# A change to a kernel

A Trainium2 kernel in raw Bass. Each change is traced through the code before it is run; then its result is given, and at the end why.

## The kernel

This version passes the check below. Parts that the changes do not touch are left out, as marked.

~~~python
from contextlib import ExitStack
import concourse.bass as bass
from concourse import mybir
FP = mybir.dt.float32
I32 = mybir.dt.int32
BF = mybir.dt.bfloat16
ALU = mybir.AluOpType
ACT = mybir.ActivationFunctionType
AX = mybir.AxisListType
P = 128
N_NODES, F, HEADS, N_EDGES, HID = 3125, 512, 4, 50000, 256
C = F // HEADS
# ... lines 13 to 15 left out
BT = 8
G = 4
EC = -(-N_EDGES // (P * G)) * G
# ... lines 19 to 24 left out
PAIRS_USED = -(-N_EDGES // P) + NT
TILES = -(-PAIRS_USED // (4 * BT)) * 4 * BT
TILES_PAD = TILES + 3 * BT
# ... lines 28 to 30 left out
ROWS_T = SLOTS // SPAN
# ... lines 32 to 34 left out
REC, REC_SRC = 8, 4
R_LOCAL, R_OTHER, R_W, R_DST, R_EA = 0, 1, 2, 3, 4
R_HEAD, R_ROW = 1, 3
LAG = 4
T_NODES, T_NEED, T_PLACE, T_DONE = 0, 32, 64, 96
# ... lines 40 to 49 left out
    def __init__(self, eng, sem, base=0):
        self.eng, self.sem, self.base, self.n = eng, sem, base, 0
# ... lines 52 to 71 left out
def edge_steps(eng, begin, step):
    begin()
    with eng.Fori(0, TILES // BT // 4) as i:
# ... lines 75 to 83 left out
def registers(nc, engine, table, row, j, low, high, n=BT):
    _, values = nc.values_load_multi_w_load_instructions(
        table[row:row + 1, bass.ds(j, n)], engines=[engine], min_val=low, max_val=high,
        skip_runtime_bounds_check_because="the numbers are clamped, or counts of tiles and pairs")
    return values
def at_least_one(eng, held, values):
    for to, value in zip(held, values):
        eng.reg_alu(to, value, 1, op=ALU.max)
    return held
def node_tiles(nc, engine, table, j):
    return registers(nc, engine, table, T_NODES, j, 0, NT)
class Scope:
# ... lines 96 to 99 left out
    def __exit__(self, *exc):
        if self.sems and exc[0] is None:
# ... lines 102 to 108 left out
    def sem(self, name):
        self.sems.append(self.nc.alloc_semaphore(f"{self.name}_{name}"))
        return self.sems[-1]
# ... lines 112 to 116 left out
        sem = self.sems[self.used % n]
# ... lines 118 to 123 left out
        for i, sem in enumerate(self.sems[:self.used]):
            eng.wait_ge(sem, (self.used - i + n - 1) // n * 16)
def scatter_by_src(nc, s, first, groups, records, slots, table):
# ... lines 127 to 129 left out
    def program(pool):
        def group(g, h, again):
# ... lines 132 to 135 left out
            pool.tensor_copy(rec[:, h, :, :], col(records, at, SC_EACH)).then_inc(staged, 1)
            pool.wait_ge(staged, g + (h + 1))
            pool.sem_inc(issued, 1)
# ... lines 139 to 151 left out
def front(nc, k, w, inp, h_table, by_dst, node_rows, by_src, low_rows, src_records, src_slots):
    with Scope(nc, "fr") as s:
# ... lines 154 to 160 left out
        records, edge_logit = s.sb("records", [P, EC, REC]), s.sb("edge_logit", [P, EC, HEADS])
# ... lines 162 to 188 left out
        turned_rows, turned, hot_copied, had_ready, had_high, had_low = (
            s.sem(n) for n in ("turned_rows", "turned", "hot_copied", "had_ready", "had_high", "had_low"))
# ... lines 191 to 205 left out
        with Scope(nc, "f1") as one:
# ... lines 207 to 228 left out
            with nc.Block() as block:
                @block.sync
                def _(sp):
# ... lines 232 to 238 left out
                    sp.dma_start(records[:, :, :].rearrange("p c f -> p (c f)"), inp["edges"]).then_inc(have["edges"], 16)
# ... lines 240 to 350 left out
                def _(act):
# ... lines 352 to 354 left out
                    def scale(n):
# ... lines 356 to 359 left out
                        act.activation(to, records[:, :, R_EA + a], ACT.Copy, scale=v_edge[:, a, hd:hd + 1]).then_inc(scaled, 1)
# ... lines 361 to 368 left out
                    for t in range(NT):
# ... lines 370 to 374 left out
                        if t == 12:
# ... lines 376 to 378 left out
                            act.copy(records[:, :, R_LOCAL], dst[:, :])
                            act.copy(records[:, :, R_DST], dst[:, :])
                            act.copy(records[:, :, R_OTHER], src[:, :])
                            act.copy(src_records[:, :, R_W], records[:, :, R_W])
# ... lines 383 to 393 left out
                def _(dve):
# ... lines 395 to 409 left out
                    dve.sem_inc(consts, 1)
# ... lines 411 to 417 left out
                    for i in range(EC // HOT_COLS):
# ... lines 419 to 434 left out
                        if i == 2:
                            dve.wait_ge(have["edges"], 16)
                            dve.tensor_reduce(ea_sum[:, :], records[:, :, R_EA:R_EA + 4].rearrange("p c f -> p f c"), AX.X,
# ... lines 438 to 492 left out
        with Scope(nc, "f2") as two:
# ... lines 494 to 504 left out
            with nc.Block() as block:
# ... lines 506 to 526 left out
                def _(pool):
                    scatter_nodes(pool, range(NODES_FIRST, NT))
                    for g in range(GROUPS):
                        here = slice(g * G, (g + 1) * G)
                        pool.wait_ge(logit_summed, g + 1)
                        pool.tensor_tensor(records[:, here, R_EA:R_EA + HEADS], src_logit[:, g % 4, :, :],
# ... lines 533 to 537 left out
                        for j in range(g * G, (g + 1) * G):
                            sem = lanes.next(pool)
                            pool.indirect_dma_start(by_dst, bass.IndirectOffsetOnAxis(dst_slots[:, j:j + 1], 0),
                                                    records[:, j, :], None).then_inc(sem, 16)
                    lanes.end(pool)
                @block.tensor
                def _(pe):
                    def turn(g):
# ... lines 546 to 551 left out
                        last.then_inc(turned, 1)
# ... lines 553 to 625 left out
                def _(act):
                    def copy_hot(g):
                        act.wait_ge(turned, g + 1)
# ... lines 629 to 648 left out
                def _(dve):
                    c = Chain(dve, own2)
                    def turn_rows(g):
# ... lines 652 to 654 left out
                        if g >= 4:
                            dve.wait_ge(slot_sum, g - 3)
                            dve.wait_ge(looked_up, g - 3)
                            dve.wait_ge(turned, g - 3)
# ... lines 659 to 719 left out
class PairTable:
    def __init__(self, k, s, w, key, table, banks, marks, need, place):
        self.k, self.w, self.here, self.table = k, w, slice(key, key + 1), table
        self.banks, self.marks, self.need, self.place = banks, marks, need, place
        self.marked, self.summed, self.needed, self.told, self.placing = (
            s.sem("pt_" + n) for n in ("marked", "summed", "needed", "told", "placing"))
    def mark(self, dve):
        at, pair = self.k.columns[0:NT, :], self.w.pair
        upto, some, less, late = (pair[:, i, self.here] for i in range(4))
        dve.tensor_scalar(self.marks[0][:, 0:TILES], at[:, 0:TILES], upto, None, ALU.is_ge)
        dve.tensor_scalar(self.marks[1][:, 0:TILES], at[:, 0:TILES], upto, less, ALU.is_ge, ALU.mult)
        dve.tensor_scalar(self.marks[2][:, 0:EC], at[:, 0:EC], late, some, ALU.is_ge, ALU.mult).then_inc(self.marked, 1)
    def sums(self, pe):
        pe.wait_ge(self.marked, 1)
        for i, width, first in ((1, TILES, 1), (0, TILES, None), (2, EC, 2 * BT + 1 - LAG)):
            last = pe.matmul(self.banks[i][:, 0:width], self.k.ones[0:NT, :], self.marks[i][:, 0:width],
                             start=True, stop=first is None)
            if first is not None:
                last = pe.matmul(self.banks[i][:, 0:width], self.k.ones[0:1, :], self.k.columns[0:1, first:first + width],
                                 start=False, stop=True)
            last.then_inc(self.summed, 1)
        ends = self.banks[2][0:1, EC:EC + NT]
        pe.matmul(ends, self.w.pair[:, 0, self.here], self.k.ident[0:NT, 0:NT], start=True, stop=False, skip_group_check=True)
        pe.matmul(ends, self.k.ones[0:1, 0:1], self.k.columns[0:1, 2 * BT:2 * BT + 1].broadcast_to([1, NT]),
                  start=False, stop=True, skip_group_check=True).then_inc(self.summed, 1)
    def needs(self, dve):
        dve.wait_ge(self.summed, 1)
        dve.tensor_scalar(self.need, self.banks[1][0:ROWS_T, 0:TILES], float(EC), None, ALU.min).then_inc(self.needed, 1)
    def rows(self, act):
        act.wait_ge(self.needed, 1)
        act.copy(self.table[T_NEED:T_NEED + 1, 0:TILES], self.need[T_NEED:T_NEED + 1, :])
        act.wait_ge(self.summed, 4)
        act.copy(self.table[0:1, T_ENDS:T_ENDS + NT], self.banks[2][0:1, EC:EC + NT])
        act.copy(self.table[T_NODES:T_NODES + 1, 0:TILES], self.banks[0][T_NODES:T_NODES + 1, 0:TILES])
        act.copy(self.table[T_DONE:T_DONE + 1, 0:EC], self.banks[2][T_DONE:T_DONE + 1, 0:EC]).then_inc(self.told, 1)
    def places(self, dve):
# ... lines 756 to 758 left out
        return dve.tensor_scalar(self.table[T_PLACE:T_PLACE + 1, 0:TILES], self.place, BT - 1, None, ALU.bitwise_and)
def attention_weights(nc, k, w, by_dst, node_rows, rec, att, acc, dst_table, background):
    R, LAST = ROWS_T, SPAN - 1
    with Scope(nc, "mx") as s:
# ... lines 763 to 769 left out
        passed, minus = s.sb("passed", [NT, TILES]), s.sb("minus", [NT, P])
        base, sel = s.sb("base", [P, SPAN // P]), s.sb("sel", [R, SPAN // P, TILES])
# ... lines 772 to 787 left out
        above_ready, below_ready, exped, turned, evicted = (s.sem(n) for n in (
            "above_ready", "below_ready", "exped", "turned", "evicted"))
# ... lines 790 to 792 left out
        pairs = PairTable(k, s, w, 0, dst_table, (p_tab, p_ends, p_carry), (passed, high[0:NT, 0, :], high[0:NT, 1, :]),
                          most[:, 0, 0:TILES], most[T_PLACE:T_PLACE + 1, 1, 0:TILES].bitcast(I32))
# ... lines 795 to 798 left out
        with nc.Block() as block:
# ... lines 800 to 806 left out
            def _(pool):
                pool.memset(rec[:, TILES:TILES_PAD, R_HEAD:R_W + 1], 0.0)
                pool.memset(rec[:, TILES:TILES_PAD, R_LOCAL], -1.0).then_inc(filled, 1)
                scatters(pool)
            @block.tensor
            def _(pe):
# ... lines 813 to 824 left out
                def turn(c):
# ... lines 826 to 828 left out
                    last.then_inc(turned, 1)
                def spread(c, channel, counts):
                    free(c)
                    for i in range(SPAN // P):
                        last = pe.matmul(p_t[c % 4][:, 0:TILES], channel[:, i * P:(i + 1) * P], sel[:, i, :],
                                         start=(i == 0), stop=(i == SPAN // P - 1 and not counts))
                    if counts:
                        last = pe.matmul(p_t[c % 4][:, 0:TILES], minus[:, :], passed[:, :], start=False, stop=True)
                    last.then_inc(turned, 1)
                pe.wait_ge(numbered, 1)
                pe.matmul(p_tab[0:NT, 0:2], k.before[0:NT, 0:NT], number[:, :], start=True, stop=True).then_inc(ranked, 1)
                pairs.sums(pe)
# ... lines 841 to 874 left out
            def _(act):
                def evict(c, to, at):
                    act.wait_ge(turned, c + 1)
                    return act.copy(tiles(to, at), turned_rows(c))
                pairs.rows(act)
                evict(0, rec[:, 0:EC, :].bitcast(I32), R_ROW).then_inc(evicted_act, 1)
                evict(1, own_att, HEADS).then_inc(evicted_act, 1)
                act.wait_ge(turned, 3)
                act.copy(rec[:, 0:TILES, R_LOCAL], p_t[2][:, 0:TILES]).then_inc(evicted_act, 1)
                act.wait_ge(turned, 4)
                act.copy(rec[:, 0:TILES, R_W], p_t[3][:, 0:TILES]).then_inc(evicted_act, 1)
# ... lines 886 to 898 left out
            def _(dve):
# ... lines 900 to 916 left out
                dve.tensor_scalar(w.pair[:, 3, :], whole_f[:, 0, :], float(LAG), None, ALU.add)
# ... lines 918 to 925 left out
                pairs.mark(dve)
# ... lines 927 to 934 left out
                pairs.needs(dve)
                dve.wait_ge(pairs.needed, 1)
                selection(dve, k, sel, base, pairs.need, R).then_inc(chosen, 1)
# ... lines 938 to 948 left out
                pairs.places(dve)
# ... lines 950 to 971 left out
                dve.wait_ge(turned, EARLY + 1)
                dve.tensor_copy(tiles(own_att, 0), turned_rows(EARLY)).then_inc(evicted_dve, 1)
                dve.wait_ge(turned, EARLY + 2)
                dve.tensor_copy(rec[:, 0:TILES, R_HEAD], p_t[(EARLY + 1) % 4][:, 0:TILES]).then_inc(evicted_dve, 1)
                for h in range(1, HEADS):
                    dve.wait_ge(turned, EARLY + h + 2)
                    dve.tensor_copy(tiles(own_att, h), turned_rows(EARLY + 1 + h)).then_inc(evicted_dve, 1)
def attention_sums(nc, k, rec, att, pairs, h_table, acc, h_all):
    RING, HOTS, HALVES = 4, 4, EC // BT
    U, WIDE = 2 * BT, F - C + ATT
    with Scope(nc, "at") as s:
# ... lines 983 to 986 left out
        gathered = [s.sem(f"gathered{n}") for n in range(BT)]
        granted, indexed, freed = s.sem("granted"), s.sem("indexed"), s.sem("freed")
        hot_ready, first_ready = s.sem("hot_ready"), s.sem("first_ready")
        weighed, summed, added = (s.sem(n) for n in ("weighed", "summed", "added"))
        held = s.sem("held")
# ... lines 992 to 997 left out
        with nc.Block() as block:
            @block.sync
            def _(sp):
                for i in range(5):
                    sp.dma_start(h_all[:, i * 5:(i + 1) * 5, :],
                                 h_table.rearrange("(t p) f -> p t f", p=P)[:, i * 5:(i + 1) * 5, :]).then_inc(held, 16)
                sp.wait_ge(held, 80)
            @block.gpsimd
            def _(pool):
                def half(g, h, more):
                    pool.wait_ge(indexed, g + (h + 1))
                    for n in range(BT):
                        pool.wait_ge(freed, g * BT + (h * BT + n + 1))
                        pool.sem_inc(granted, 1)
                        pool.indirect_dma_start(
                            rows[:, n, 0:F], None, h_table,
                            bass.IndirectOffsetOnAxis(index[:, h, n:n + 1], 0)).then_inc(gathered[n], 16)
                halves(pool, half)
            @block.scalar
            def _(act):
                least = [act.alloc_register(f"{s.name}_done{n}") for n in range(BT)]
                def stage(g, h):
                    act.copy(index[:, h % 2, :], col(other, g * BT + h * BT, BT)).then_inc(indexed, 1)
                def give(g, h, n):
                    act.copy(rows[:, n:n + LAG, F:F + ATT], att[:, bass.ds(g * BT + (h * BT + n + 1), LAG), 0:ATT])
                def half(g, h, more):
                    done = at_least_one(act, least, registers(nc, mybir.EngineType.Activation, pairs, T_DONE,
                                                              g * BT + h * BT, 1, TILES + 2 * BT))
                    for n in range(BT):
                        if n == 2 and more:
                            stage(g, h + 1)
                        act.wait_ge(gathered[n], g * 16 + (h + 1) * 16)
                        act.wait_ge(summed, done[n])
                        act.sem_inc(freed, 1)
                        if n % LAG == LAG - 1 and (more or n + 1 < BT):
# ... lines 1033 to 1038 left out
                act.sem_inc(freed, BT - LAG)
# ... lines 1040 to 1043 left out
            def _(pe):
                pe.sem_inc(summed, 2 * BT)
                pe.sem_inc(added, RING)
                least = [pe.alloc_register(f"{s.name}_need{n}") for n in range(BT // 2)]
                with pe.Fori(0, TILES // U) as i:
                    at = i * U
                    for r in range(U):
                        n, matrix = r % BT, r % (2 * HOTS)
                        if n == 0:
                            place = registers(nc, mybir.EngineType.PE, pairs, T_PLACE, at + r, 0, BT - 1)
                            need = at_least_one(pe, least, registers(nc, mybir.EngineType.PE, pairs, T_NEED,
                                                                     at + r, 1, EC)[1::2])
                        if r % HOTS == 0:
                            pe.wait_ge(hot_ready, i * (U // HOTS) + (r // HOTS + 1))
# ... lines 1058 to 1063 left out
                        pe.matmul(part[r % RING][:, F - C:F], hot_first[:, matrix, :],
                                  rows[:, bass.ds(place[n], 1), 0:C].rearrange("p o f -> p (o f)"),
                                  start=True, stop=True).then_inc(summed, 1)
            @block.vector
            def _(dve):
                def mark(j, n):
                    dve.tensor_tensor(hot[:, n:n + HOTS, :], k.columns[:, 0:P].unsqueeze(1).broadcast_to([P, HOTS, P]),
                                      rec[:, bass.ds(j, HOTS), R_LOCAL].unsqueeze(2).broadcast_to([P, HOTS, P]),
                                      ALU.is_equal).then_inc(hot_ready, 1)
# ... lines 1073 to 1077 left out
                dve.wait_ge(hot_ready, 1)
                weigh_first(0, 0)
                with dve.Fori(0, TILES // U) as i:
                    at = i * U
                    for r in range(U):
                        n = r % BT
                        if n == 0:
                            tile = node_tiles(nc, mybir.EngineType.DVE, pairs, at + r)
                        if r % HOTS == 0:
                            dve.wait_ge(summed, at + (r + 2 * BT))
                            mark(at + (r + HOTS), (r + HOTS) % (2 * HOTS))
                        if r % HOTS == 2:
                            dve.wait_ge(hot_ready, i * (U // HOTS) + (r // HOTS + 2))
                            weigh_first(at + (r - 2 + HOTS), (r - 2 + HOTS) % (2 * HOTS))
                        dve.wait_ge(summed, at + (r + 2 * BT + 1))
# ... lines 1093 to 1095 left out
def batch_norm(nc, k, w, inp, acc, h_all, background):
    with Scope(nc, "bn") as s:
# ... lines 1098 to 1103 left out
        loaded, own, ready, summed, centred = (s.sem(n) for n in ("loaded", "own", "ready", "summed", "centred"))
# ... lines 1105 to 1107 left out
        with nc.Block() as block:
# ... lines 1109 to 1113 left out
            def _(pe):
# ... lines 1115 to 1118 left out
                last.then_inc(summed, 1)
# ... lines 1120 to 1144 left out
            def _(dve):
# ... lines 1146 to 1174 left out
                dve.wait_ge(summed, 1)
# ... lines 1176 to 1182 left out
                dve.wait_ge(loaded, 16)
                dve.tensor_tensor(w.bn_scale[:, :], std[:, :], gamma[:, :], ALU.mult)
class Records:
    def __init__(self, k, s, source, rec, pairs, banks, sel):
        self.k, self.source, self.rec, self.pairs = k, source, rec, pairs
        self.zt = s.sb("zt", [ROWS_T, SPAN, REC_SRC])
        self.numbers, self.minus = s.sb("numbers", [T_NEED + 1, TILES_PAD]), s.sb("minus", [1, P])
        self.base, self.sel = s.sb("base", [P, SPAN // P]), sel
        self.p_need, self.p_row, self.p_weight, self.p_local = banks
        self.loaded, self.told, self.spread, self.chosen, self.turned, self.filled, self.rowed, self.copied = (s.sem(n) for n in (
            "loaded", "told", "spread", "chosen", "turned", "filled", "rowed", "copied"))
    def load(self, sp):
        sp.dma_start(self.zt[:, :, :].rearrange("p r f -> p (r f)"),
                     self.source[0:SLOTS, :].rearrange("(p r) f -> p (r f)", p=ROWS_T)).then_inc(self.loaded, 16)
    def fill(self, pool):
        pool.memset(self.rec[:, TILES:TILES_PAD, R_LOCAL], -1.0).then_inc(self.filled, 1)
    def choose(self, dve):
        dve.memset(self.minus[:, :], -float(P))
        dve.scalar_tensor_tensor(self.base[:, :], self.k.pf[:, 0:SPAN // P], float(SPAN // P),
                                 self.k.columns[:, 1:1 + SPAN // P], ALU.mult, ALU.add)
        for row in (T_NODES, T_NEED):
            last = dve.tensor_copy(self.numbers[row:row + 1, 0:TILES], self.pairs[row:row + 1, 0:TILES])
        last.then_inc(self.told, 1)
        dve.wait_ge(self.told, 1)
        dve.wait_ge(self.spread, 1)
        selection(dve, self.k, self.sel, self.base, self.p_need[0:ROWS_T, 0:TILES], ROWS_T).then_inc(self.chosen, 1)
    def turn(self, pe):
        numbers, ident = self.numbers, self.k.ident[0:ROWS_T, 0:ROWS_T]
        pe.wait_ge(self.told, 1)
        pe.matmul(self.p_need[:, 0:TILES], self.k.ones[T_NEED:T_NEED + 1, :], numbers[T_NEED:T_NEED + 1, 0:TILES],
                  start=True, stop=True).then_inc(self.spread, 1)
        pe.wait_ge(self.loaded, 16)
        for i in range(SPAN // P):
            last = pe.transpose(self.p_row[:, i * ROWS_T:(i + 1) * ROWS_T], self.zt[:, i * P:(i + 1) * P, R_OTHER], ident)
        last.then_inc(self.turned, 1)
        pe.wait_ge(self.chosen, 1)
        for i in range(SPAN // P):
            last = pe.matmul(self.p_weight[:, 0:TILES], self.zt[:, i * P:(i + 1) * P, R_W], self.sel[:, i, :],
                             start=(i == 0), stop=(i == SPAN // P - 1))
        last.then_inc(self.turned, 1)
        for i in range(SPAN // P):
            pe.matmul(self.p_local[:, 0:TILES], self.zt[:, i * P:(i + 1) * P, R_LOCAL], self.sel[:, i, :],
                      start=(i == 0), stop=False)
        pe.matmul(self.p_local[:, 0:TILES], self.minus[:, :], numbers[T_NODES:T_NODES + 1, 0:TILES],
                  start=False, stop=True).then_inc(self.turned, 1)
    def tiles(self, bank):
        return bank[:, 0:SPAN // P * ROWS_T].rearrange("p (i r) -> p i r", i=SPAN // P)
    def rows(self, act):
        act.wait_ge(self.turned, 1)
        act.copy(self.rec[:, 0:EC, R_ROW].bitcast(I32).rearrange("p (r i) -> p i r", i=SPAN // P),
                 self.tiles(self.p_row)).then_inc(self.rowed, 1)
        act.wait_ge(self.rowed, 1)
    def others(self, act):
        act.wait_ge(self.turned, 2)
        act.copy(self.rec[:, 0:TILES, R_W], self.p_weight[:, 0:TILES])
        act.wait_ge(self.turned, 3)
        act.copy(self.rec[:, 0:TILES, R_LOCAL], self.p_local[:, 0:TILES]).then_inc(self.copied, 1)
        act.wait_ge(self.copied, 1)
    def known(self, dve):
        dve.wait_ge(self.filled, 1)
        dve.wait_ge(self.copied, 1)
class OwnPart:
    def __init__(self, s, weight, bias, part):
        self.weight, self.bias, self.part = weight, bias, part
        self.bank = s.ctx.enter_context(s.nc.psum_tensor(f"{s.name}_own", [P, 2, F], FP))
        self.multiplied, self.taken = s.sem("own_multiplied"), s.sem("own_taken")
    def multiply(self, pe, t):
        pe.wait_ge(self.taken, t + 1)
        for i in range(F // P):
            last = pe.matmul(self.bank[:, t % 2, :], self.part[:, t, i * P:(i + 1) * P], self.weight[:, i, :],
                             start=(i == 0), stop=(i == F // P - 1))
        last.then_inc(self.multiplied, 1)
    def take(self, dve, t):
        dve.wait_ge(self.multiplied, t + 1)
        dve.tensor_tensor(self.part[:, t, :], self.bank[:, t % 2, :], self.bias[:, :], ALU.add).then_inc(self.taken, 1)
def aggregate(nc, k, name, rec, pairs, table, width, acc, fetch=(), source=None, first=None, beside=None):
    RING = 16 if source is None else 8
    with Scope(nc, name) as s:
        rows = s.sb("rows", [P, BT, width])
        hot = s.sb("hot", [P, RING, P])
# ... lines 1263 to 1270 stand in the diff
        records = None
        if source is not None:
            banks = [s.ps(f"pt{i}", [P, F]) for i in range(4)]
            records = Records(k, s, source, rec, pairs, banks, rows[0:ROWS_T, BT - LAG:BT, 0:TILES])
        other = rec[:, :, :].bitcast(I32)
        if beside is not None:
            own = OwnPart(s, *beside)
        with nc.Block() as block:
            @block.sync
            def _(sp):
                if records is not None:
# ... lines 1282 to 1298 stand in the diff
            def _(pool):
# ... lines 1300 to 1309 stand in the diff
                def open_bank(t):
                    here = part[:, t % BANKS, 0:width]
                    begin = act.activation(here, zero, ACT.Copy, scale=0.0) if first is None else act.copy(here, first[:, t, 0:width])
                    begin.then_inc(opened if t else opened_first, 1)
                if records is not None:
                    records.rows(act)
                    records.others(act)
                held = [act.alloc_register(f"{s.name}_ends{n}") for n in range(BT)]
                act.wait_ge(blanked, 1)
                for t in range(BANKS):
                    open_bank(t)
                for t in range(NT):
                    n = t % BT
                    if n == 0:
                        ends = at_least_one(act, held, registers(nc, mybir.EngineType.Activation, pairs, 0, T_ENDS + t, 1,
                                                                 TILES + 2 * BT, min(BT, NT - t)))
                    if t:
                        act.wait_ge(opened, t)
                    act.wait_ge(summed, ends[n])
                    act.copy(acc[:, t, 0:width], part[:, t % BANKS, 0:width]).then_inc(evicted, 1)
                    if t + BANKS < NT:
                        act.wait_ge(evicted, t + 1)
                        open_bank(t + BANKS)
                act.wait_ge(evicted, NT)
                act.sem_inc(opened, 1)
            @block.vector
            def _(dve):
                dve.memset(blank[:, :], 0.0).then_inc(blank_made, 1)
                if records is not None:
                    records.choose(dve)
                    records.known(dve)
                for j in range(TILES):
                    if j >= RING and j % 4 == 0:
                        dve.wait_ge(summed, 2 * BT + j - RING + 4)
                    dve.tensor_scalar(hot[:, j % RING, :], k.columns[:, 0:P], rec[:, j, R_LOCAL:R_LOCAL + 1],
                                      rec[:, j, R_W:R_W + 1], ALU.is_equal, ALU.mult).then_inc(hot_ready, 1)
                    if beside is not None and j % (2 * BT) == 2 * BT - 1 and j // (2 * BT) < NT:
                        own.take(dve, j // (2 * BT))
            @block.tensor
            def _(pe):
                if records is not None:
                    records.turn(pe)
                pe.wait_ge(blank_made, 1)
                for b in range(BANKS):
                    last = pe.matmul(part[:, b, :], k.ones[0:1, :], blank[:, :], start=True, stop=True, skip_group_check=True)
                last.then_inc(blanked, 1)
                pe.wait_ge(opened_first, 1)
                pe.wait_ge(opened, BANKS - 1)
                pe.sem_inc(summed, 2 * BT)
                held = [pe.alloc_register(f"{s.name}_need{n}") for n in range(BT // 2)]
                turn = [pe.alloc_register(f"{s.name}_turn{n}") for n in range(BT)]
                def body(i, h):
                    g = i * 2
                    at = g * BT + h * BT
                    place = registers(nc, mybir.EngineType.PE, pairs, T_PLACE, at, 0, BT - 1)
                    need = at_least_one(pe, held, registers(nc, mybir.EngineType.PE, pairs, T_NEED, at, 1, EC)[1::2])
                    tile = node_tiles(nc, mybir.EngineType.PE, pairs, at)
                    at_least_one(pe, turn, tile)
                    for n in range(BT):
                        u = h * BT + n
                        if n % 4 == 0:
                            pe.wait_ge(hot_ready, g * BT + (u + 4))
                        if n % 2 == 0:
                            pe.wait_ge(arrived, need[n // 2])
                        pe.wait_ge(opened, turn[n])
                        pe.matmul(part[:, bass.ds(tile[n] % BANKS, 1), 0:width].rearrange("p o f -> p (o f)"), hot[:, u % RING, :],
                                  rows[:, bass.ds(place[n], 1), :].rearrange("p o f -> p (o f)"),
                                  start=False, stop=True, skip_group_check=True).then_inc(summed, 1)
                if beside is not None:
                    pe.sem_inc(own.taken, 2)
                    for i in range(TILES // BT // 2):
                        body(i, 0)
                        if i < NT:
                            own.multiply(pe, i)
                        body(i, 1)
                else:
                    with pe.Fori(0, TILES // BT // 2) as i:
                        body(i, 0)
                        body(i, 1)
def node_pass(nc, k, s, norm, y, out, loads, read_in, finish, roots, background, weight, place, table, acc, begin=None, late=None):
# ... lines 1390 to 1392 left out
    done = [s.sem(f"done{i}") for i in parts]
# ... lines 1394 to 1397 left out
    with nc.Block() as block:
        @block.sync
        def _(sp):
            for sem in [applied, kept] + done:
                sp.sem_inc(sem, 4)
            def load(t, q):
                sp.wait_ge(done[read_in], t + 1)
# ... lines 1405 to 1413 left out
        def _(dve):
            def part(i):
                def run(t, q):
# ... lines 1417 to 1423 left out
                    finish[i][0](dve, c, t, q).then_inc(done[i], 1)
# ... lines 1425 to 1429 left out
            if begin is not None:
                begin(dve)
            in_turn(dve, *((part(i), -i) for i in parts), *([] if late is None else [(after, -lag - 2)]))
        @block.tensor
        def _(pe):
            product.begin(pe)
            in_turn(pe, (lambda t, q: product.turn(pe, t, q), 0), (lambda t, q: product.multiply(pe, t, q), -1),
                    unroll=place is not None)
        @block.scalar
        def _(act):
            def root(i):
                def run(t, q):
                    act.wait_ge(done[i], t + 5)
                    roots[i](act, q).then_inc(rooted[i], 1)
                return run
            def apply(t, q):
                act.wait_ge(done[-1], t + 5)
                product.slot_free(act, t)
                if late is not None:
# ... lines 1449 to 1454 left out
class FollowUp:
    def __init__(self, k, s, width, weight, source, made, offset, depth=F, place=None):
        self.k, self.weight, self.source, self.made, self.offset = k, weight, source, made, offset
        self.depth, self.place = depth, place
        if place is None:
# ... lines 1460 to 1463 left out
        self.turned, self.copied, self.multiplied, self.used = (
            s.sem("fu_" + n) for n in ("turned", "copied", "multiplied", "used"))
    def begin(self, pe):
        for sem, n in ((self.turned, 4), (self.used, 4), (self.copied, 2), (self.multiplied, 2)):
            pe.sem_inc(sem, n)
    def slot_free(self, eng, t):
        eng.wait_ge(self.turned, t + 1)
        eng.wait_ge(self.used, t + 1)
    def turn(self, pe, t, q):
# ... lines 1473 to 1476 left out
        last.then_inc(self.turned, 1)
    def copy(self, act, t, q):
        act.wait_ge(self.turned, t + 5)
        act.wait_ge(self.multiplied, t + 1)
        act.copy(self.place(t, q), self.p_t[q % 2][:, :]).then_inc(self.copied, 1)
    def multiply(self, pe, t, q):
        turned = self.place(t, q)
        pe.wait_ge(self.copied, t + 3)
        pe.wait_ge(self.used, t + 3)
        for i in range(self.depth // P):
            last = pe.matmul(self.banks[q % 2][:, :], turned[:, i * P:(i + 1) * P],
# ... lines 1488 to 1492 left out
class Norm:
# ... lines 1494 to 1499 left out
    def moments(self, dve, c, y, q):
        c.run(dve.bn_stats(self.st[:, q, :], y))
        dve.sem_inc(self.passed, 1)
# ... lines 1503 to 1513 left out
def gat_output(nc, k, w, inp, x0, x1, table, acc, src_table, background):
    with Scope(nc, "n1") as s:
# ... lines 1516 to 1525 left out
        marks, need = s.sb("marks", [NT, 3, TILES]), s.sb("need", [ROWS_T, TILES])
        pairs = PairTable(k, s, w, 1, src_table, [s.ps(f"p_tab{i}", [P, F]) for i in range(3)],
                          [marks[:, i, :] for i in range(3)], need[:, :], s.sb("place", [P, TILES], I32)[T_PLACE:T_PLACE + 1, :])
        with nc.Block() as block:
            @block.sync
            def _(sp):
                sp.dma_start(beta[:, :], inp["beta"].partition_broadcast(P)).then_inc(constant, 16)
                sp.dma_start(w1[:, :, :], inp["W1"].rearrange("(t p) n -> p t n", p=P)).then_inc(constant, 16)
                for sem in (added, applied):
                    sp.sem_inc(sem, 4)
                for q in range(4):
                    sp.sem_inc(stored[q], 16)
# ... lines 1538 to 1552 left out
            def _(pe):
                product.begin(pe)
                pairs.sums(pe)
# ... lines 1556 to 1558 left out
            def _(dve):
                pairs.mark(dve)
                pairs.needs(dve)
                pairs.places(dve)
# ... lines 1563 to 1579 left out
            def _(act):
# ... lines 1581 to 1594 left out
                pairs.rows(act)
                in_turn(act, (root, 0), (apply, -1), (scale, -2), (lambda t, q: product.copy(act, t, q), -3), (take, -4))
def gcn_hidden(nc, k, w, b1, w2, table, acc, background):
    with Scope(nc, "n2") as s:
# ... lines 1599 to 1601 left out
        with nc.Block() as block:
# ... lines 1603 to 1615 left out
            def _(dve):
# ... lines 1617 to 1619 left out
                def relu(t, q):
                    dve.wait_ge(biased, t + 1)
                    dve.wait_ge(product.turned, t + 1)
# ... lines 1623 to 1629 left out
def gcn_output(nc, k, w, b2, w_neigh, w_self, b_self, b_neigh, x1, turned, table, acc, background):
    with Scope(nc, "n3") as s:
# ... lines 1632 to 1655 left out
        node_pass(nc, k, s, norm, y, out, lambda t, q: [(x[:, q, :], rows_of(x1, t))], 1,
                  [(product, 2 + norm.MOMENTS), (add, 3 + norm.MOMENTS), (norm.factors, norm.FACTORS)],
                  [root, norm.root], background(s), w_neigh,
                  lambda t, q: turned[:, bass.ds(t, 1), :].rearrange("p o f -> p (o f)"), table, acc, with_own_row)
# ... lines 1660 to 1672 left out
def conv_output(nc, k, result, acc):
    with Scope(nc, "n5") as s:
# ... lines 1675 to 1679 left out
        with nc.Block() as block:
            @block.sync
            def _(sp):
                sp.sem_inc(applied, 4)
                for q in range(4):
                    sp.sem_inc(stored[q], 16)
# ... lines 1686 to 1712 left out
def build(nc, inp, result):
# ... lines 1714 to 1723 left out
    with Scope(nc, "k") as held:
        k, w = Held(), Held()
        k.ident, k.before = held.sb("ident", [P, P]), held.sb("before", [P, P])
        k.ident_b, k.shift, k.pf = held.sb("ident_b", [P, P], BF), held.sb("shift", [P, P]), held.sb("pf", [P, P])
        k.ones, k.last_rows = held.sb("ones", [P, P]), held.sb("last_rows", [P, P])
        k.columns = held.sb("columns", [P, TILES_PAD])
        k.eps_ln, k.eps_bn = held.sb("eps_ln", [P, 1]), held.sb("eps_bn", [P, 1])
        w.node_logit = held.sb("node_logit", [P, NT * 2 * HEADS])
        w.node_rec, w.node_row = held.sb("node_rec", [P, NT, REC]), held.sb("node_row", [P, NT], I32)
        w.bn_scale = held.sb("bn_scale", [P, F])
        w.dinv, w.rdeg = held.sb("dinv", [P, NT]), held.sb("rdeg", [P, NT])
        dst_pairs, src_pairs = (held.sb(n, [P, TILES_PAD + NT], I32) for n in ("dst_pairs", "src_pairs"))
        w.counts, w.starts = held.sb("counts", [NT, 2]), held.sb("starts", [NT, 2])
        w.pair = held.sb("pair", [NT, 4, 2])
        src_records, src_slots = held.sb("src_records", [P, EC, REC_SRC]), held.sb("src_slots", [P, EC], I32)
        front(nc, k, w, inp, h_table, by_dst, node_rows, by_src, low_rows, src_records, src_slots)
        rec = held.sb("rec", [P, TILES_PAD, REC_SRC])
        acc = held.sb("acc", [P, NT + 1, ACCW])
# ... lines 1742 to 1795 left out
def laid_out(np, a):
# ... lines 1797 to 1809 left out
    def turned(name):
        return np.ascontiguousarray(np.asarray(a[name]).T)
    return {
# ... lines 1813 to 1817 left out
        "W_self_t": turned("L2_gnn_W_self"), "b_self": flat("L2_gnn_b_self"),
        "W_neigh_t": turned("L2_gnn_W_neigh"), "b_neigh": flat("L2_gnn_b_neigh"),
        "W3": rows("L3_gnn_weight"), "b3": flat("L3_gnn_bias"),
    }
~~~

## The check

Each version is built for the chip and then run in the instruction-level simulator with its race detector on. The run must end, and the outputs must be finite and agree with the reference within bounds. A version can fail by a data race, a semaphore race, a deadlock, NaN or inf, wrong values, a read of memory that it has not written, or a refusal by the build. The simulator fills memory that was never written with NaN and refuses most reads of bytes that still belong to an earlier tile.

## Change 1, to the kernel above

~~~diff
--- before.py
+++ after.py
@@ -1263,8 +1263,7 @@
         blank = s.sb("blank", [1, F])
         part = s.ctx.enter_context(nc.psum_tensor(f"{name}_part", [P, BANKS, F], FP))
         gathered = [s.sem(f"gathered{n}") for n in range(BT)]
-        arrived, freed = s.sem("arrived"), s.sem("freed")
-        hot_ready, summed = s.sem("hot_ready"), s.sem("summed")
+        arrived, hot_ready, summed = (s.sem(n) for n in ("arrived", "hot_ready", "summed"))
         blank_made, blanked, opened_first, opened, evicted = (
             s.sem(n) for n in ("blank_made", "blanked", "opened_first", "opened", "evicted"))
         fetched = s.sem("fetched")
@@ -1282,17 +1281,9 @@
                     records.load(sp)
                 for to, of in fetch:
                     sp.dma_start(to, of).then_inc(fetched, 16)
-                held = [sp.alloc_register(f"{s.name}_done{n}") for n in range(BT)]
-                sp.sem_inc(freed, BT - LAG)
                 for e in range(EC):
-                    n = e % BT
-                    if n == 0:
-                        done = at_least_one(sp, held, registers(nc, mybir.EngineType.SP, pairs, T_DONE, e, 1,
-                                                                TILES + 2 * BT))
-                    sp.wait_ge(gathered[n], (e // BT + 1) * 16)
+                    sp.wait_ge(gathered[e % BT], (e // BT + 1) * 16)
                     sp.sem_inc(arrived, 1)
-                    sp.wait_ge(summed, done[n])
-                    sp.sem_inc(freed, 1)
                 if fetch:
                     sp.wait_ge(fetched, 16 * len(fetch))
             @block.gpsimd
@@ -1300,10 +1291,15 @@
                 if records is not None:
                     records.fill(pool)
                     pool.wait_ge(records.rowed, 1)
+                held = [[pool.alloc_register(f"{s.name}_done{h}{n}") for n in range(BT)] for h in range(2)]
                 for e in range(EC):
-                    pool.wait_ge(freed, e + 1)
+                    if e >= BT:
+                        pool.wait_ge(summed, held[e // BT % 2][e % BT])
                     pool.indirect_dma_start(rows[:, e % BT, :], None, table,
                                             bass.IndirectOffsetOnAxis(other[:, e, R_ROW:R_ROW + 1], 0)).then_inc(gathered[e % BT], 16)
+                    if e % BT == BT - LAG and e + LAG < EC:
+                        at_least_one(pool, held[(e + LAG) // BT % 2],
+                                     registers(nc, mybir.EngineType.Pool, pairs, T_DONE, e, 1, TILES + 2 * BT))
             @block.scalar
             def _(act):
                 zero = k.ones[:, 0:1].broadcast_to([P, width])
~~~

### Trace

1. The diff, hunk by hunk.
 - Hunk 1 drops semaphore `freed` from `aggregate`; `arrived`, `hot_ready` and `summed` remain.
 - Hunk 2 (sync engine) drops `held`, `sp.sem_inc(freed, BT - LAG)`, the T_DONE loads, `sp.wait_ge(summed, done[n])` and `sp.sem_inc(freed, 1)`. The `gathered` wait and the `arrived` increment stay.
 - Hunk 3 (Pool) adds 2x8 registers, replaces `pool.wait_ge(freed, e + 1)` by a wait on `summed` for `e >= BT` only, and loads eight T_DONE entries at each `e % 8 == 4`. The buffer guarded is `rows`, [P, 8, width].

2. Constants. EC = ceil(50000/512)*4 = 98*4 = 392, which is 49 blocks of 8. BT = 8 and LAG = 4. NT is not printed; 3125 nodes in tiles of 128 give 25, so PAIRS_USED = 391 + 25 = 416 and TILES = 416.

3. What does T_DONE[e] mean? In `sums`, bank 2 takes `columns` from `2 * BT + 1 - LAG` = 13, so it holds e + 13 plus marks that start at `late`, and `late` includes `float(LAG)`. With c = e - 4 the base is c + 17, that is 2*BT + c + 1. So T_DONE[e] is the value of `summed` once column e - 4 has been consumed. T_DONE[0..3] have bases 13 to 16, which the initial `pe.sem_inc(summed, 2 * BT)` meets.

4. Are the new register indices right? At e = 4, (4+4)//8%2 = 1, so `held[1]` takes T_DONE[4..11], covering columns 0..7. At e = 8, `held[1][0]` = T_DONE[4], column 0, the previous user of slot 0. At e = 15, `held[1][7]` = T_DONE[11], column 7. At e = 12, `held[0]` is filled for e = 16..23 while e = 13..15 still read `held[1]`. Middle trip e = 200: loaded at e = 196 from T_DONE[196], column 192, slot 0. Last: e = 380 loads T_DONE[380..387] for e = 384..391; e = 388 fails `e + LAG < EC`. From e = 8 on the indices are exact.

5. Can `gathered[n]` be raised for the next trip while sync still waits on the earlier one? Pool's e = 8 waits for column 0's matmuls. Those matmuls waited on `arrived` at their `need`, and the raise of `arrived` follows sync's wait `sp.wait_ge(gathered[e % BT], (e // BT + 1) * 16)`. The odd `need` taken by `[1::2]` is the later of its pair. The DMA's 16 is therefore seen before the next one on that semaphore is issued, and the counter cannot run ahead.

6. Could it deadlock? In its loop sync now waits only for gathers. Pool waits for `summed` of a column eight back. PE waits for `arrived`, `hot_ready` and `opened`. A matmul for column c needs gather c, which needs column c - 8. No cycle appears; the sync engine no longer holds `arrived` back on `summed`.

7. Are the new operands legal? Register loads with `mybir.EngineType.Pool` read an SBUF int32 table row, bounded by 1 and TILES + 16. The table was complete before `aggregate` as its other users require. Sixteen held registers plus eight loaded ones compare with PE's 4 + 8 + 8 + 8 + 8 in `body`. The allocator is not shown, and nothing printed objects.

8. What did the removed waits order for the first block, e = 0..7? Old code: `freed` starts at 4, so e = 0..3 go at once. For e = 4, `freed >= 5` needs sync to finish its e = 0 trip, including `sp.wait_ge(summed, done[0])` with done[0] at least 13. `summed` rises from 0 first at `pe.sem_inc(summed, 2 * BT)`, which stands after `records.turn(pe)`, `blanked`, and `pe.wait_ge(opened_first, 1)`. So the old gathers into slots 4..7 were issued only after PE was past `records.turn`. The new `if e >= BT` leaves e = 4..7 without any wait.

9. Does anything else live in slots 4..7 at that time? `records = Records(k, s, source, rec, pairs, banks, rows[0:ROWS_T, BT - LAG:BT, 0:TILES])`. The last argument becomes `self.sel`, so `sel` is exactly slots 4, 5, 6, 7 of `rows`, first TILES = 416 elements. `choose` writes it with `selection(dve, ..., self.sel, ...)`, and `turn` reads it as `self.sel[:, i, :]` in the `p_weight` and `p_local` matmuls.

10. Does `pool.wait_ge(records.rowed, 1)` close that? `rowed` is raised by `rows(act)` after `act.wait_ge(self.turned, 1)`. The first `turned` follows the transposes of R_OTHER into `p_row`. In PE's order `pe.wait_ge(self.chosen, 1)` and both sets of matmuls on `sel` come after that increment. The DVE's `selection` waits only on `told` and `spread`, so it may still be writing. `rowed` therefore orders neither the writing nor the reading of `sel` before Pool goes on.

11. Any further wait on Pool? `records.fill` is a memset before, and the gathers for e = 0..3 only increment `gathered`. The T_DONE load stands after the e = 4 gather and touches `pairs` only. So `pool.indirect_dma_start(rows[:, 4, :], ...)` is issued with no order to the PE reads of `sel[:, 0, :]`; likewise e = 5, 6, 7 with `sel[:, 1..3, :]`. The partitions 0..ROWS_T - 1 overlap the 128 gathered rows. The Trainium skill's architecture page says engines run in parallel and meet only through semaphores, and here there is none.

12. Does the branch run? It needs `source is not None`. The calls of `aggregate` are in left-out lines, but `Records` has no other user, and `src_records` and `by_src` are built for it. In calls without `source` slots 4..7 hold nothing earlier, so the change is sound there.

13. Forecast. Slot reuse from column 8 on, the semaphores and the progress of the engines hold. The fault is the unguarded gather into slots 4..7 against the selection matrix kept there: an unordered DMA write against DVE writes and PE reads. The race detector should name it irrespective of timing; wrong weights or locals would be the later symptom.

Verdict before the run: it fails with a data race (chance of passing: 4 in 100).

### Result

The version failed with a data race.

~~~text
RaceCondition: Single-core race (core 0)
WRITE(g4_rows) without proper synchronization with prior op READ(g4_rows) which is PE instruction #7835, but this WRITE is only synchronized with PE instructions through #7830. The current op is SDMA packets on SWDGE queue 0 (qPoolDynamic) engines 0,1,2,3,4,5,6,7,8,9,10,11,12,13,14,15 (#2381 on engine 0).
Prior Instruction I-46259 :  PE Matmult out=[dt.float32@g4_pt3_set:[[512, 128], [1, 416]]] in=[dt.float32@g4_rows_set+2048:[[4096, 98], [1, 416]], dt.float32@g4_zt_set:[[2048, 98], [4, 128]]] start_tensor_calc=True stop_tensor_calc=False tile_size=(128, 128) tile_position=(0, 0) 
Current Instruction I-42754 :  PL DMACopy out=[dt.float32@g4_rows_set+2048:[[4096, 128], [1, 512]]] in=[dt.float32@support_set:[[512, 3200], [1, 512]], dt.int32@rs_rec_src_set+19:[[1760, 128], [1, 1]], R[Pool_last_index_42752]] queue=qPoolDynamic mode=Copy oob_is_err=True cce_op=AluOpType.bypass single_packet=False ant_dge_precooked=False  update:S[g4_gathered4]+=16
~~~

## Trying a fix

Steps 8 to 10 found it: `g4_rows_set+2048` is slot 4, PE #7835 the first `p_local` matmul on `sel[:, 0, :]`, and #7830, through `rowed`, the last transpose. The repair must hold slots 4 to 7 until `records.turn` has finished; one Pool wait for `summed` at `2 * BT` does.

~~~diff
--- before.py
+++ after.py
@@ -1296,4 +1296,6 @@
                     if e >= BT:
                         pool.wait_ge(summed, held[e // BT % 2][e % BT])
+                    elif records is not None and e == BT - LAG:
+                        pool.wait_ge(summed, 2 * BT)
                     pool.indirect_dma_start(rows[:, e % BT, :], None, table,
                                             bass.IndirectOffsetOnAxis(other[:, e, R_ROW:R_ROW + 1], 0)).then_inc(gathered[e % BT], 16)
~~~

PE adds 16 to `summed` only after `opened_first`, which follows the `blanked` matmuls and so every matmul on `sel`. Gathers 4 to 7 follow the wait in Pool's order. No deadlock appears: that addition needs only `rowed`, the copies and the opened banks, no gather. Later increments of `summed` follow the counted one. The risk left is a later order on `gathered`, now indirect through `arrived` and `summed`, that the first race hid. Chance of passing: 90 in 100.

The patched version passed the check.

The run confirms that the race is gone and that no second one showed on `gathered`; the patched version was not run on a chip. The patch cures the fault but adds more order than needed: gathers 4 to 7 also wait for the opened banks, so that overlap is given up. "needs only `rowed`, the copies and the opened banks" is false: PE also waits for `told`, `loaded`, `chosen` and `blank_made`, none raised by a gather.

## Why change 1 failed

A wait protects a buffer only if the increment it counts follows the last reader; `rowed` does not follow the readers of `sel`. Before the change, sync's `sp.wait_ge(summed, done[0])` stood between them and the increment that takes `freed` to 5.

The rule comes from the message and the code. The Trainium skill's architecture page calls unsynchronised access to the same memory a real hazard, so a chip could compute from an overwritten selection matrix (not run).

The trace in hindsight. The forecast was right, by the real cause. Steps 9 to 11 decided it, and they hold.

Step 7 left the register allocator open; this version was built and ran as far as the race, so it did not refuse. Step 2 inferred NT, whose line is left out, and the 416 in the message fits TILES. The possible race with the DVE's writes of `sel`, named in step 10, is not in the message; the patched version's wait for `summed` covers it too, since PE reads `sel` only after `chosen`.

To carry over. When a change removes a slot-free semaphore and lets the first trips run unguarded, check whether those slots hold a scratch view of the same buffer, and whether the remaining wait follows its last reader.
